# A change to a kernel

A Trainium2 kernel in raw Bass. Each change is traced through the code before it is run; then its result is given, and at the end why.

## The inputs

From the reference program:

~~~python
kernel_name = 'mk_flamingo_gated_d1_seqx_r4_f5d648'
~~~

The reference program's inputs, by name, type and shape:

~~~text
x: float32 [4, 512, 256]
ctx_2048: float32 [4, 512, 512]
g_xattn: float32 [1]
g_ffn: float32 [1]
L0_xattn_w_qkv: float32 [768, 256]
L0_xattn_w_proj: float32 [256, 256]
L0_xattn_b_proj: float32 [256]
L0_ffn_router_w: float32 [256, 8]
L0_ffn_w1: float32 [8, 256, 1024]
L0_ffn_w2: float32 [8, 1024, 256]
L0_ffn_bias: float32 [1, 1, 256]
~~~

## The kernel

This version passes the check below. Parts that the changes do not touch are left out, as marked.

~~~python
from contextlib import ExitStack
import concourse.bass as bass
from concourse import mybir
ALU = mybir.AluOpType
ACT = mybir.ActivationFunctionType
F32 = mybir.dt.float32
F32R = mybir.dt.float32r
BF16 = mybir.dt.bfloat16
U32 = mybir.dt.uint32
I32 = mybir.dt.int32
AX_X = mybir.AxisListType.X
P = 128
B, T, C = 4, 512, 256
H, D = 16, 16
TC = 512
NKEY = TC + T
KT = NKEY // P
QT = T // P
G, HG = 4, 4
NGROUP = B * G
E, F, TOPK = 8, 1024, 2
EW = 32
NTOK = B * T
CAP = NTOK // E
SLOTS = TOPK * CAP
NSLOT = E * SLOTS
ROW = C + TOPK + 1
NPART = 3
PAIRS = [(0, 0), (0, 1), (0, 2), (1, 0), (1, 1), (2, 0)]
KROWS = len(PAIRS) * D
AROWS = KROWS + NPART
EPS = 1e-5
ROOT_SEED = 1597463007.0
NEWTON = 3
NORM_LINKS = 7 + 3 * NEWTON
NOBODY = 1 << 20
DROPPED = 1 << 16
SLOTS_PER_GROUP = 16
STEPS = NGROUP * SLOTS_PER_GROUP
PERIOD = G * SLOTS_PER_GROUP
LEAD = 24
TURN = PERIOD - LEAD
UNITS_AFTER = {B - 2: (2, 2, 2, 2, 2), B - 1: (2, 2, 2, 4, 4)}
NP = 4
# ... lines 45 to 69 left out
ROUTE_AT = {7: ["attn_t0"], 8: ["attn_t1"], 10: ["proj0"], 11: ["stats0"], 12: ["proj1"],
# ... lines 71 to 74 left out
LAST_EARLY = {STEPS - 23: "last_t0", STEPS - 19: "last_proj0", STEPS + 2: "last_proj_2", STEPS + 6: "last_proj_3"}
LAST_ROUTE_AT = {7: ["last_t1"], 8: ["last_proj1", "variance"] + ["newton"] * NEWTON + ["norm0", "norm1"],
                 9: ["last_x1_t"], 10: ["router", "router_t", "softmax", "top2", "expert_of", "ranks", "scatter"]}
SHARED = ("last_t0", "last_t1", "turn_out", "turn_max", "attn_t0", "attn_t1", "proj0", "proj1", "x1_t0", "x1_t1", "router", "router_t",
          "ranks")
TURNS = 2 * G + 9
class Tally:
    def __init__(self):
        self.n, self.reg, self.per = 0, None, 0
    def step(self, m=1):
        self.n += m
    def at(self, d=0):
        return self.n + d if self.reg is None else self.reg * self.per + (self.n + d)
    def begin(self, reg, per):
        self.reg, self.per, self.n0 = reg, per, self.n
    def end(self, turns):
        assert self.n - self.n0 == self.per, (self.n - self.n0, self.per)
        self.n, self.reg = self.n0 + self.per * turns, None
def build(nc, x_in, ctx_kT, ctx_v, g_x, g_f, w_qkvT, w_projT, b_proj, router_w, w1, w2, bias, out):
    stack = ExitStack()
    phase1 = ExitStack()
    phase2 = ExitStack()
    def sb(name, shape, dt, where=stack):
        return where.enter_context(nc.sbuf_tensor(name, shape, dt))
    def sem(name):
        return stack.enter_context(nc.semaphore(name))
    with stack:
# ... lines 102 to 108 left out
        tanh_g = sb("tanh_g", [P, 2], F32)
        b_row = sb("b_row", [P, C], F32)
        bias_row = sb("bias_row", [P, C], F32)
        x_sb = sb("x_sb", [P, B * QT, C], F32)
# ... lines 113 to 115 left out
        meanvar = sb("meanvar", [P, B * QT, 2], F32)
        rstd = sb("rstd", [P, B * QT], F32)
        var = sb("var", [P, B * QT], F32)
        held_p = sb("held_p", [P, 10], F32)
        held = sb("held", [P, 2], F32)
# ... lines 121 to 127 left out
        o_natT = sb("o_natT", [P, 2, T], F32, phase1)
        w_p = sb("w_p", [P, 2, C], F32, phase1)
        w_r = sb("w_r", [P, 2, EW], F32, phase1)
        lgT = sb("logits_T", [P, P], F32, phase1)
        xd = sb("xd", [P, QT, ROW], F32, phase1)
        x1T = sb("x1T", [P, 2, T], F32, phase1)
        rden = sb("rden", [P, QT, HG], F32, phase1)
        mx = sb("mx", [P, 2, SLOTS_PER_GROUP], F32, phase1)
        neg_m = sb("neg_m", [SLOTS_PER_GROUP, P], F32, phase1)
        neg_parts = sb("neg_parts", [SLOTS_PER_GROUP, NPART, P], BF16, phase1)
        lmax = sb("lmax", [P, QT], F32, phase1)
        lshift = sb("lshift", [P, QT, E], F32, phase1)
        lexp = sb("lexp", [P, QT, E], F32, phase1)
# ... lines 141 to 146 left out
        hot_sum = sb("hot_sum", [P, TOPK * E], F32, phase1)
        carry = sb("carry", [P, TOPK * E], BF16, phase1)
        pos = sb("pos", [P, QT, TOPK * E], F32, phase1)
        over = sb("over", [P, QT, TOPK * E], F32, phase1)
        slot_f = sb("slot_f", [P, QT, TOPK], F32, phase1)
        slot_u = sb("slot_u", [P, QT, TOPK], U32, phase1)
        parts = sb("parts", [P, NPART, 4, T], BF16, phase1)
        c_parts = sb("c_parts", [P, NPART, 2, T], BF16, phase1)
        empty = sb("empty", [P, ROW], F32, phase1)
        with ExitStack() as early:
            xn = sb("xn", [P, QT, C], F32, early)
            xnT = sb("xnT", [P, 2, T], F32, early)
            w_qkv = sb("w_qkv", [P, 2, 3 * C], F32, early)
            qk = sb("qk", [P, 4, T], F32, early)
            ctxk = sb("ctxk", [P, 2, T], F32, early)
        pexp = [sb(f"pexp{i}", [P, HG, T], F32, phase1) for i in range(NP)]
        phase1.close()
        w1_p = [[sb(f"w1_{h}0", [P, 2, F], F32R, phase2) for h in ("hi", "lo")]]
        w2_p = [[sb(f"w2_{h}0", [P, F // P, C], F32R, phase2) for h in ("hi", "lo")]]
        w1_raw.append(sb("w1_raw1", [P, 2, F], F32, phase2))
        w2_raw.append(sb("w2_raw1", [P, F // P, C], F32, phase2))
# ... lines 168 to 176 left out
        ps = stack.enter_context(nc.psum_tensor("ps", [P, 8, 512], F32))
        q_dram = nc.dram_tensor("q_parts", (B, NPART, C, T), BF16, kind="Internal").ap()
        k_dram = nc.dram_tensor("k_parts", (B, NPART, C, NKEY), BF16, kind="Internal").ap()
        slot_dram = nc.dram_tensor("slot_rows", (NSLOT, ROW), F32, kind="Internal").ap()
        chain_v, chain_p = sem("chain_v"), sem("chain_p")
# ... lines 182 to 189 left out
        parts_done, cparts_done = [sem("q_parts_done"), sem("k_parts_done")], sem("cparts_done")
        parts_out, cparts_out = [sem("q_parts_stored"), sem("k_parts_stored")], sem("cparts_stored")
        xb_done = sem("xb_done")
# ... lines 193 to 196 left out
        st_ready, exp_done = sem("scores_ready"), sem("exp_done")
        pv_done, o_copied = sem("pv_done"), sem("o_copied")
        v_set = sem("v_set")
        misc_ready, misc_free = sem("misc_ready"), sem("misc_free")
        shift_done = sem("shift_parts_done")
        x1_done, xd_done = sem("x1_done"), sem("xd_done")
        last_ready, x1T_done = sem("last_ready"), sem("x1T_done")
        lexp_done, hot_done, slot_done = sem("lexp_done"), sem("hot_done"), sem("slot_done")
        res_done, res_out, scattered = sem("residual_done"), sem("residual_stored"), sem("scattered")
        w_raw_in = [sem(f"w_raw_in{i}") for i in range(2)]
        xe_in = [sem(f"xe_in{i}") for i in range(2)]
        xeT_ready, xeT_done = sem("xeT_ready"), sem("xeT_done")
        w_hi, w1_lo, w2_lo = sem("w_hi"), sem("w1_lo"), sem("w2_lo")
# ... lines 210 to 212 left out
        xd_free = sem("xd_free")
        def bank(i, n=1):
            return ps[:, i, :] if n == 1 else ps[:, i:i + n, :]
        def pieces(x):
            flat = x[:, :, :].rearrange("p a b -> p (a b)")
            return [flat[:, 0:F], flat[:, F:2 * F]]
        def scores_bank(c, j):
            return bank(j if c > STEPS - LEAD and c % 2 else 4 + j)
        MISC = bank(7)
        SPE = SLOTS // P
        FT = F // P
        def run_steps(eng, steps, tallies, turn=TURN):
            steps(0, turn)
            with eng.Fori(0, B - 1) as i:
                for t, per in tallies:
                    t.begin(i, per)
                steps(turn, turn + PERIOD, i)
                for t, per in tallies:
                    t.end(B - 1)
            steps(turn + PERIOD * (B - 1), STEPS + PERIOD)
# ... lines 233 to 236 left out
            def load_ctxk(b):
                sp.wait_ge(cparts_done, b + 1)
                sp.dma_start(ctxk[:, :, :], ctx_kT[b].rearrange("(m p) t -> p m t", p=P)).then_inc(ctxk_in, 16)
            def store_ctx(b):
                sp.wait_ge(cparts_done, b + 2)
                for i in range(NPART):
                    sp.dma_start(k_dram[b, i, :, 0:TC].rearrange("(m p) t -> p m t", p=P),
                                 c_parts[:, i, :, :]).then_inc(cparts_out, 16)
                if b + 1 < B:
                    load_ctxk(b + 1)
            def store_qk(b):
                for half, dram in enumerate((q_dram[b], k_dram[b, :, :, TC:NKEY])):
                    sp.wait_ge(parts_done[half], b + 2)
                    for i in range(NPART):
                        sp.dma_start(dram[i].rearrange("(m p) t -> p m t", p=P),
                                     parts[:, i, 2 * half:2 * half + 2, :]).then_inc(parts_out[half], 16)
            def wait_stored(b):
                sp.wait_ge(cparts_out, 3 * 16 * (b + 2))
                for half in range(2):
                    sp.wait_ge(parts_out[half], 3 * 16 * (b + 2))
            def fill_slots(piece):
                n = NSLOT // P // 4
                sp.wait_ge(empty_done, 1)
                sp.dma_start(slot_dram.rearrange("(n p) c -> p n c", p=P)[:, piece * n:(piece + 1) * n, :],
                             empty[:, :].rearrange("p (o c) -> p o c", o=1).to_broadcast([P, n, ROW])) \
                    .then_inc(empty_out, 16)
            def shift_rows(g):
                sp.wait_ge(shift_done, shifts.at())
                for i in range(NPART):
                    sp.dma_start(q6[KROWS + i:KROWS + i + 1, HG * g:HG * (g + 1), :]
                                 .rearrange("o h (q t) -> o (h q) t", t=P),
                                 neg_parts[:, i, :]).then_inc(shift_in[g], 16)
            def load_weights(e, k):
                sp.dma_start(w1_raw[k][:, :, :], w1[bass.ds(e, 1)].rearrange("a (k p) f -> p (a k) f", p=P)) \
                    .then_inc(w_raw_in[k], 16)
                sp.dma_start(w2_raw[k][:, :, :], w2[bass.ds(e, 1)].rearrange("a (k p) c -> p (a k) c", p=P)) \
                    .then_inc(w_raw_in[k], 16)
            def load_rows(e, k):
                sp.dma_start(xe[k][:, :, :], slot_dram[bass.ds(e * SLOTS, SLOTS), :]
                             .rearrange("(s p) c -> p s c", p=P)).then_inc(xe_in[k], 16)
            def load_group(b, g):
                for r, (pq, pk) in enumerate(PAIRS):
                    sp.dma_start(q6[r * D:(r + 1) * D, HG * g:HG * (g + 1), :],
                                 q_dram[bass.ds(b, 1), pq, HG * D * g:HG * D * (g + 1), :]
                                 .rearrange("a (h d) t -> d (a h) t", d=D)).then_inc(qk_in[g], 16)
                    sp.dma_start(k6[r * D:(r + 1) * D, HG * g:HG * (g + 1), :],
                                 k_dram[bass.ds(b, 1), pk, HG * D * g:HG * D * (g + 1), :]
                                 .rearrange("a (h d) t -> d (a h) t", d=D)).then_inc(qk_in[g], 16)
# ... lines 285 to 323 left out
            def steps(c0, c1, i=0):
                for c in range(c0, c1):
                    for what, n in steps_at(c):
                        if what == "scores":
                            st.step(2)
                        elif what == "load":
                            sp.wait_ge(st_ready, st.at(-4))
                            load_group(i + n // G, n % G)
                        elif what == "turn_max":
                            shifts.step()
                            shift_rows(n % G)
# ... lines 335 to 341 left out
            def reload(n, k):
                sp.wait_ge(w1_lo, n * 2 + 2)
                sp.wait_ge(w2_lo, n * 2 + 2)
                load_weights(n + 2, k)
                sp.wait_ge(y_done, (n + 1) * SPE + 2)
                load_rows(n + 2, k)
# ... lines 348 to 352 left out
        def _(pool):
            link_n = Tally()
            def link(ins):
                ins.then_inc(chain_p, 1)
                link_n.step()
                pool.wait_ge(chain_p, link_n.at())
            def touch(k):
                return pool.tensor_tensor(held_p[:, k:k + 1], held_p[:, 9:10], held_p[:, 9:10], ALU.mult)
            def hold(k):
                touch(k).then_inc(chain_p, 1)
                link_n.step()
            def copy(dst, src):
                names = {2: "p (a) -> p a", 3: "p (a b) -> p a b", 4: "p (a b c) -> p a b c"}[len(src.shape)]
                units = {k: 1 for k in "abc"[:len(src.shape) - 2]}
                one = held_p[0:src.shape[0], 9:10].rearrange(names, **units)
                return pool.tensor_tensor(dst, src, one.to_broadcast(list(src.shape)), ALU.mult)
            def spread(row, n):
                return row[:, :].rearrange("p (o c) -> p o c", o=1).to_broadcast([P, n, C])
# ... lines 371 to 391 left out
            def batch(b):
                pool.wait_ge(ctxk_in, (b + 1) * 16)
                pool.wait_ge(cparts_out, (b + 1) * (3 * 16))
                link(copy(c_parts[:, 0], ctxk[:, :, :]))
                link(pool.tensor_tensor(ctxk[:, :, :], ctxk[:, :, :], c_parts[:, 0], ALU.subtract))
                link(copy(c_parts[:, 1], ctxk[:, :, :]))
                pool.tensor_tensor(c_parts[:, 2], ctxk[:, :, :], c_parts[:, 1], ALU.subtract) \
                    .then_inc(cparts_done, 1)
            pv, turn, rt = Tally(), Tally(), Tally()
            def set_v(b, g):
                for half in range(2):
                    ins = copy(
                        v_ones[:, half * QT:(half + 1) * QT, HG * g:HG * (g + 1), 0:D],
                        v_stash[:, half, bass.ds(b, 1), :, HG * D * g:HG * D * (g + 1)]
                        .rearrange("p o t (h d) -> p (o t) h d", d=D))
                ins.then_inc(v_set, 1)
            def cut_max():
                pool.wait_ge(misc_free, turn.at())
                link(copy(neg_parts[:, 0, :], neg_m[:, :]))
                link(pool.tensor_tensor(neg_m[:, :], neg_m[:, :], neg_parts[:, 0, :], ALU.subtract))
                link(copy(neg_parts[:, 1, :], neg_m[:, :]))
                pool.tensor_tensor(neg_parts[:, 2, :], neg_m[:, :], neg_parts[:, 1, :], ALU.subtract) \
                    .then_inc(shift_done, 1)
            def last_part(b):
                pool.wait_ge(middle_done, b + 1)
                pool.tensor_tensor(parts[:, 2, 0:2, :], qk[:, 0:2, :], parts[:, 1, 0:2, :], ALU.subtract) \
                    .then_inc(parts_done[0], 1)
# ... lines 419 to 437 left out
            pool.wait_ge(xn_done, B)
            pool.tensor_tensor(x_sb[:, :, :], x_sb[:, :, :], spread(b_row, B * QT), ALU.add).then_inc(xb_done, 1)
            def cut_w1(n, k):
                for j, (lo, raw, hi) in enumerate(zip(pieces(w1_p[k][1]), pieces(w1_raw[k]), pieces(w1_p[k][0]))):
                    pool.wait_ge(w_hi, n * 4 + (j + 1))
                    pool.tensor_tensor(lo, raw, hi, ALU.subtract).then_inc(w1_lo, 1)
            def steps(c0, c1, i=0):
                for c in range(c0, c1):
                    for what, n in steps_at(c):
                        if what in SHARED:
                            turn.step()
                        if what == "norm1" and c >= STEPS:
                            cut_w1(0, 0)
                        if what == "values":
                            pv.step()
                        elif what == "set_v":
                            pool.wait_ge(pv_done, pv.at(-1 - 2 * KT))
                            set_v(i + n // G, n % G)
                        elif what == "turn_max":
                            pool.wait_ge(shift_in[(n - 1) % G], (i + ((n - 1) // G + 1)) * (16 * NPART))
                            cut_max()
                        elif what == "scatter":
                            rt.step()
                            pool.wait_ge(empty_out, 4 * 16)
                            pool.wait_ge(slot_done, rt.at())
                            hold(0)
                            for t in range(QT):
                                for k in range(TOPK):
                                    pool.indirect_dma_start(
                                        out=slot_dram, out_offset=bass.IndirectOffsetOnAxis(
                                            ap=slot_u[:, t, k:k + 1], axis=0),
                                        in_=xd[:, t, :], in_offset=None,
                                        bounds_check=NSLOT - 1, oob_is_err=False).then_inc(scattered, 16)
                            pool.wait_ge(xd_done, rt.at())
                            rows = x_sb[:, bass.ds(i * QT + n * QT, QT), :]
                            pool.tensor_tensor(rows, rows, spread(bias_row, QT), ALU.add).then_inc(res_done, 1)
                            pool.wait_ge(res_done, rt.at())
                            hold(1)
                            pool.dma_start(out[bass.ds(i * T + n * T, T), :].rearrange("(q p) c -> p q c", p=P),
                                           rows).then_inc(res_out, 16)
                            pool.wait_ge(scattered, rt.at() * (QT * TOPK * 16))
                            touch(2).then_inc(xd_free, 1)
            run_steps(pool, steps, [(pv, G * KT), (turn, TURNS), (rt, 1), (link_n, 3 * G + 2)])
            def add_rows(n, k):
                pool.wait_ge(tok_done, n + 1)
                link(touch(8))
                for s in range(SPE):
                    pool.wait_ge(y_done, n * SPE + (s + 3))
                    hold(3 + s)
                    pool.indirect_dma_start(
                        out=out, out_offset=bass.IndirectOffsetOnAxis(ap=tok_u[k][:, s:s + 1], axis=0),
                        in_=y_sb[k][:, s, :], in_offset=None, bounds_check=NTOK - 1, oob_is_err=False,
                        compute_op=ALU.add).then_inc(added, 16)
                pool.wait_ge(added, n * (SPE * 16) + SPE * 16)
                touch(7).then_inc(rows_added, 1)
# ... lines 493 to 503 left out
        @block.scalar
        def _(act):
            act.sem_inc(qkv_out, 6)
            act.sem_inc(h_out, 4)
            act.wait_ge(gate_in, 32)
            act.activation(tanh_g[:, :], gates[:, :], ACT.Tanh).then_inc(gates_done, 1)
            st, kt_n, turn, oc, rt, tmax = (Tally() for _ in range(6))
            def evict(dst, scale=1.0, src=MISC):
                turn.step()
                act.wait_ge(misc_ready, turn.at())
                return act.activation(dst, src, ACT.Copy, scale=scale).then_inc(misc_free, 1)
            def cut_high(n, k):
                act.wait_ge(w_raw_in[k], (n - k) * 16 + 32)
                for raw, part in ((w1_raw, w1_p), (w2_raw, w2_p)):
                    for hi, src in zip(pieces(part[k][0]), pieces(raw[k])):
                        act.activation(hi, src, ACT.Copy).then_inc(w_hi, 1)
            def turn_max():
                tmax.step()
                evict(neg_m[:, :], -1.0, MISC[0:SLOTS_PER_GROUP, 0:P])
            def project(b, last=False):
                for k in range(2):
                    act.wait_ge(xnT_ready, b * 2 + (k + 1))
                    act.activation(xnT[:, k, :], bank(6 + k), ACT.Copy).then_inc(xnT_done, 1)
                for j in range(2):
                    act.wait_ge(qkv_ready, b * 6 + (j + 1))
                    act.activation(v_stash[:, 1, bass.ds(b, 1), 2 * j:2 * j + 2, :].rearrange("p o t c -> p (o t c)"),
                                   bank(6 + j), ACT.Copy).then_inc(qkv_out, 1)
                for m in range(4):
                    if m % 2 == 0:
# ... lines 533 to 536 left out
                    act.activation(qk[:, m, :], bank(4 + m % 2), ACT.Copy, scale=scale)
                    act.activation(parts[:, 0, m, :], bank(4 + m % 2), ACT.Copy, scale=scale).then_inc(qkv_out, 1)
                    if m == 2:
                        act.wait_ge(high_done, b + 1)
                        act.activation(parts[:, 1, 0:2, :], qk[:, 0:2, :], ACT.Copy).then_inc(middle_done, 1)
                        if last:
                            turn_max()
# ... lines 544 to 546 left out
            def steps(c0, c1, i=0):
                for c in range(c0, c1):
                    for what, n in steps_at(c):
                        if what == "scores":
                            kt, pair = c % SLOTS_PER_GROUP // 2, c % 2
                            buf = pexp[kt % NP]
                            if pair == 0:
                                kt_n.step()
                                if c >= 2 * NP:
                                    act.wait_ge(pv_done, kt_n.at(-NP))
                            for j in range(2):
                                st.step()
                                act.wait_ge(st_ready, st.at())
                                act.activation(buf[:, 2 * pair + j, :], scores_bank(c, j), ACT.Exp).then_inc(exp_done, 1)
                        elif what == "copy_out":
                            oc.step()
                            act.wait_ge(pv_done, oc.at() * KT)
                            act.wait_ge(misc_ready, turn.at())
                            act.activation(o_t[:, :], bank(6), ACT.Copy).then_inc(o_copied, 1)
                        elif what == "turn_max":
                            act.wait_ge(shift_done, tmax.at())
                            turn_max()
                        elif what in ("attn_t0", "attn_t1"):
                            evict(o_natT[:, int(what[-1]), :])
                        elif what in ("last_t0", "last_t1"):
                            evict(o_natT[:, int(what[-1]), :])
                        elif what in ("x1_t0", "x1_t1"):
                            evict(x1T[:, int(what[-1]), :])
                        elif what == "router":
                            evict(lgT[:, :], src=MISC[:, 0:P])
                        elif what == "last_x1_t":
                            act.wait_ge(last_ready, 3)
                            act.activation(x1T[:, 0, :], bank(4), ACT.Copy).then_inc(x1T_done, 1)
                        elif what in SHARED:
                            turn.step()
                        elif what == "softmax":
                            rt.step()
                            act.wait_ge(misc_free, turn.at())
                            act.activation(lexp[:, :, :], lshift[:, :, :], ACT.Exp).then_inc(lexp_done, 1)
                        if what == "last_t1":
                            cut_high(0, 0)
            for half in range(2):
                act.wait_ge(parts_done[half], B + 1)
            act.wait_ge(cparts_done, B + 1)
            run_steps(act, steps, [(st, 2 * PERIOD), (kt_n, G * KT), (turn, TURNS), (oc, G), (rt, 1), (tmax, G)])
            def hidden(n):
                for f in range(FT):
                    act.wait_ge(h_ready, n * FT + (f + 1))
                    act.wait_ge(hid_done, n * FT + (f + 1))
                    act.activation(hid[:, f % 4, :], bank(2 + f % 4), ACT.Gelu_apprx_tanh).then_inc(h_out, 1)
                    act.wait_ge(h_out, n * FT + (f + 5))
                    act.activation(hid_p[0][:, f, :], hid[:, f % 4, :], ACT.Copy).then_inc(hhi_done, 1)
            hidden(0)
            with act.Fori(0, (E - 2) // 2) as j:
# ... lines 601 to 607 left out
        def _(dve):
            link_n = Tally()
            def link(ins):
                ins.then_inc(chain_v, 1)
                link_n.step()
                dve.wait_ge(chain_v, link_n.at())
            def hold():
                dve.tensor_copy(held[:, 0:1], held[:, 1:2]).then_inc(chain_v, 1)
                link_n.step()
            def x_row(b, t):
                return x_sb[:, bass.ds(b * QT + t, 1), :].rearrange("p o c -> p (o c)")
            def moments(slots, row):
                for t in slots:
                    ins = dve.bn_stats(stats[:, t, :], row(t))
                return ins
            def variance(slots):
                hold()
                for t in slots:
                    ins = dve.bn_aggr(meanvar[:, t, :], stats[:, t, :])
                link(ins)
                at = slice(slots[0], slots[-1] + 1)
                link(dve.tensor_scalar(var[:, at], meanvar[:, at, 1], EPS, None, ALU.add))
                link(dve.tensor_scalar(rstd[:, at].bitcast(I32), var[:, at].bitcast(I32), -0.5, ROOT_SEED,
                                       ALU.mult, ALU.add))
            def newton(slots):
                at = slice(slots[0], slots[-1] + 1)
                link(dve.scalar_tensor_tensor(out=root_t[:, at], in0=rstd[:, at], scalar=-0.5, in1=rstd[:, at],
                                              op0=ALU.mult, op1=ALU.mult))
                link(dve.tensor_tensor(root_t[:, at], root_t[:, at], var[:, at], ALU.mult))
                link(dve.scalar_tensor_tensor(out=rstd[:, at], in0=root_t[:, at], scalar=1.5, in1=rstd[:, at],
                                              op0=ALU.add, op1=ALU.mult))
            def normalise(dst, b, tiles, slot=0):
                for t in tiles:
                    ins = dve.tensor_scalar(dst[:, t, 0:C], x_row(b, t), meanvar[:, slot + t, 0:1],
                                            rstd[:, slot + t:slot + t + 1], ALU.subtract, ALU.mult)
                return ins
            def norms_of(slots):
                link(moments(slots, lambda t: x_sb[:, t, :]))
                variance(slots)
                for _ in range(NEWTON):
                    newton(slots)
            def cut_q(b):
                dve.wait_ge(qkv_out, b * 6 + 10)
                dve.tensor_tensor(qk[:, 0:2, :], qk[:, 0:2, :], parts[:, 0, 0:2, :], ALU.subtract) \
                    .then_inc(high_done, 1)
            def cut_k(b):
                dve.wait_ge(qkv_out, b * 6 + 12)
                x = qk[:, 2:4, :]
                link(dve.tensor_tensor(x, x, parts[:, 0, 2:4, :], ALU.subtract))
                link(dve.tensor_copy(parts[:, 1, 2:4, :], x))
                dve.tensor_tensor(parts[:, 2, 2:4, :], x, parts[:, 1, 2:4, :], ALU.subtract) \
                    .then_inc(parts_done[1], 1)
            unit, turn, rt = Tally(), Tally(), Tally()
            def row_max(u):
                unit.step()
                dve.wait_ge(s_ready, unit.at())
                group, j = u // SLOTS_PER_GROUP, u % SLOTS_PER_GROUP
                dve.reduce_max(mx[:, group % 2, j:j + 1], bank(2 * (u % 2), 2).rearrange("p a t -> p (a t)"),
                               AX_X).then_inc(max_done, 1)
            def normalise_next(b):
                for t in range(QT):
                    slot = b * QT + t
                    ins = dve.tensor_scalar(xn[:, t, :], x_row(b, t), at_slot(meanvar[:, :, 0], slot),
                                            at_slot(rstd, slot), ALU.subtract, ALU.mult)
                ins.then_inc(xn_done, 1)
            def at_slot(x, slot):
                return x[:, bass.ds(slot, 1)]
            def next_batch(b):
                dve.wait_ge(xnT_ready, (b + 1) * 2)
                normalise_next(b + 1)
# ... lines 678 to 705 left out
            def wait_turn():
                turn.step()
                dve.wait_ge(misc_ready, turn.at())
            def per_row(x, n, shape):
                return x.rearrange("p (q o) -> p q o", o=1).to_broadcast(shape)
            def steps(c0, c1, i=0):
                for c in range(c0, c1):
                    for what, n in steps_at(c):
                        if what == "max":
                            row_max(n)
                        elif what == "turn_out":
# ... lines 717 to 719 left out
                            g = n % G
                            dve.tensor_tensor(
                                o_nat[:, :, HG * D * g:HG * D * (g + 1)].rearrange("p q (h d) -> p q h d", d=D),
                                o4[:, :, :, 0:D],
                                rden[:, :, :].rearrange("p q (h o) -> p q h o", o=1).to_broadcast([P, QT, HG, D]),
                                ALU.mult).then_inc(misc_free, 1)
                        elif what in ("proj0", "proj1"):
                            wait_turn()
                            j = int(what[-1])
                            rows = x_sb[:, bass.ds((i + n) * QT + 2 * j, 2), :].rearrange("p o c -> p (o c)")
                            dve.wait_ge(xb_done, 1)
                            dve.scalar_tensor_tensor(out=rows, in0=MISC, scalar=tanh_g[:, 0:1], in1=rows,
                                                     op0=ALU.mult, op1=ALU.add).then_inc(misc_free, 1)
                        elif what == "last_proj1":
                            for j in range(2):
                                rows = x_sb[:, n * QT + 2 * j:n * QT + 2 * j + 2, :]
                                dve.wait_ge(last_ready, j + 1)
                                link(dve.scalar_tensor_tensor(out=rows, in0=bank(2 - 2 * j, 2)[:, :, 0:C], scalar=tanh_g[:, 0:1], in1=rows,
                                                              op0=ALU.mult, op1=ALU.add))
# ... lines 739 to 741 left out
                        elif what == "last_x1_t":
                            dve.wait_ge(last_ready, 4)
                            dve.tensor_copy(x1T[:, 1, :], bank(5)).then_inc(x1T_done, 1)
                            cut_w2(0, 0, 0)
                            cut_w2(0, 0, 1)
                        elif what in ("stats0", "stats1"):
                            dve.wait_ge(misc_free, turn.at())
                            hold()
                            half = int(what[-1])
                            ins = moments(range(2 * half, 2 * half + 2), lambda t: x_row(i + n, t))
                            if half:
                                link(ins)
                        elif what == "variance":
                            variance(range(QT))
                        elif what == "newton":
                            newton(range(QT))
                        elif what == "norm0":
                            rt.step()
                            dve.wait_ge(xd_free, rt.at())
                            normalise(xd, i + n, (0, 1))
                        elif what == "norm1":
                            normalise(xd, i + n, (2, 3)).then_inc(x1_done, 1)
                        elif what == "router_t":
                            wait_turn()
                            lg = MISC[:, 0:P].rearrange("p (q e) -> p q e", e=EW)[:, :, 0:E]
                            link(dve.tensor_reduce(lmax[:, :], lg, AX_X, ALU.max))
                            dve.tensor_tensor(lshift[:, :, :], lg, per_row(lmax[:, :], E, [P, QT, E]),
                                              ALU.subtract).then_inc(misc_free, 1)
                        elif what == "top2":
                            dve.wait_ge(lexp_done, rt.at())
                            link(dve.tensor_reduce(lsum[:, :], lexp[:, :, :], AX_X, ALU.add))
                            link(dve.reciprocal(lsum[:, :], lsum[:, :]))
# ... lines 774 to 794 left out
                        elif what == "ranks":
# ... lines 796 to 800 left out
                            dve.tensor_scalar(over[:, :, :], rk, float(CAP), float(DROPPED), ALU.is_ge, ALU.mult) \
                                .then_inc(misc_free, 1)
                            link(dve.tensor_reduce(hot_sum[:, :], hot[:, :, :].rearrange("p q n -> p n q"),
                                                   AX_X, ALU.add))
                            dve.wait_ge(misc_free, turn.at())
                            dve.tensor_tensor(carry[:, :], carry[:, :], hot_sum[:, :], ALU.add)
                            link(dve.tensor_tensor(pos[:, :, :], pos[:, :, :], over[:, :, :], ALU.add))
# ... lines 808 to 812 left out
                            turn.step()
            def cut_w2(n, k, j):
                dve.wait_ge(w_hi, n * 4 + (j + 3))
                dve.tensor_tensor(pieces(w2_p[k][1])[j], pieces(w2_raw[k])[j], pieces(w2_p[k][0])[j],
                                  ALU.subtract).then_inc(w2_lo, 1)
            turn.step()
            run_steps(dve, steps, [(unit, PERIOD), (turn, TURNS), (rt, 1),
                                   (link_n, G + NORM_LINKS + 1 + 8 + 4)])
            def cut_rows(n, k):
                for c in range(2):
                    dve.wait_ge(xeT_ready, n * 2 + (c + 1))
                    link(dve.tensor_copy(xeT[0][:, c, :], bank(c)))
                    dve.tensor_tensor(xeT[1][:, c, :], bank(c), xeT[0][:, c, :], ALU.subtract).then_inc(xeT_done, 1)
                dve.wait_ge(rows_added, n + 1)
                dve.tensor_copy(tok_u[k][:, :], xe[k][:, :, ROW - 1]).then_inc(tok_done, 1)
            def results(n, k):
                for s in range(SPE):
                    dve.wait_ge(y_ready, n * SPE + (s + 1))
                    w = C + s * P // CAP
                    dve.tensor_scalar(y_sb[k][:, s, :], bank(6 + s % 2)[:, 0:C], xe[k][:, s, w:w + 1], None,
                                      ALU.mult).then_inc(y_done, 1)
            def hidden(n, k, first=False):
                for f in range(FT):
                    dve.wait_ge(hhi_done, n * FT + (f + 1))
                    dve.tensor_tensor(hid_p[1][:, f, :], hid[:, f % 4, :], hid_p[0][:, f, :], ALU.subtract) \
                        .then_inc(hid_done, 1)
                    if f in (1, 3) and not first:
                        cut_w2(n, k, f // 2)
            cut_rows(0, 0)
            hidden(0, 0, first=True)
            def expert(n, k):
                cut_rows(n, k)
                results(n - 1, 1 - k)
                hidden(n, k)
# ... lines 847 to 854 left out
        def _(pe):
# ... lines 856 to 858 left out
            def max_scores(u, i=0):
                g, j = u // SLOTS_PER_GROUP, u % SLOTS_PER_GROUP
                head, qt = g % G * HG + j // QT, j % QT
                if j == 0:
                    pe.wait_ge(qk_in[g % G], (i + (g // G + 1)) * (2 * 16 * len(PAIRS)))
                if u >= 2:
                    pe.wait_ge(max_done, unit.at(-1))
                for half in range(2):
                    mm = pe.matmul(bank(2 * (u % 2) + half), q6[0:KROWS, head, qt * P:(qt + 1) * P],
                                   k6[0:KROWS, head, half * 512:(half + 1) * 512], start=True, stop=True)
                mm.then_inc(s_ready, 1)
                unit.step()
            def take_turn(u=None):
                if u is None:
                    pe.wait_ge(misc_free, turn.at())
                turn.step()
            def turn_max(g, first=False):
                pe.wait_ge(max_done, group_units(g))
                take_turn(0 if first else None)
                pe.transpose(MISC[0:SLOTS_PER_GROUP, 0:P], mx[:, g % 2, :], ident[:, :]).then_inc(misc_ready, 1)
            tm = Tally()
            def group_units(g):
                tm.step()
                return tm.at() * SLOTS_PER_GROUP
            def project(b, counts=()):
                def units(point):
                    if counts:
                        for _ in range(counts[point]):
                            max_scores(unit.n)
# ... lines 888 to 917 left out
            def steps(c0, c1, i=0):
                for c in range(c0, c1):
                    s = c % SLOTS_PER_GROUP
                    for what, n in steps_at(c):
# ... lines 922 to 990 left out
                        elif what in ("last_proj0", "last_proj_2", "last_proj_3", "last_proj1"):
                            if what in ("last_proj0", "last_proj1"):
                                pe.wait_ge(misc_free, turn.at())
                                pe.wait_ge(consts_in, 4 * 16)
                            else:
                                pe.wait_ge(exp_done, 2 * STEPS)
                            half = int(what == "last_proj1")
                            tiles = {"last_proj0": (0, 1), "last_proj1": range(QT)}.get(what, (int(what[-1]),))
                            for t in tiles:
                                mm = pe.matmul(bank((2 + t) % QT)[:, 0:C], o_natT[:, half, t * P:(t + 1) * P],
                                               w_p[:, half, :], start=(half == 0), stop=(half == 1))
                                if half and t % 2:
                                    mm.then_inc(last_ready, 1)
                        elif what == "last_x1_t":
                            pe.wait_ge(x1_done, rt.at())
                            for k in range(2):
                                for q in range(QT):
                                    mm = pe.transpose(bank(4 + k)[:, q * P:(q + 1) * P], xd[:, q, k * P:(k + 1) * P],
                                                      ident[:, :])
                                mm.then_inc(last_ready, 1)
                        elif what == "router":
# ... lines 1012 to 1019 left out
                        elif what == "router_t":
                            take_turn()
                            pe.transpose(MISC[:, 0:P], lgT[:, :], ident[:, :]).then_inc(misc_ready, 1)
                        elif what == "ranks":
                            take_turn()
# ... lines 1025 to 1033 left out
            def to_out(c):
                return -1 if c < STEPS else 0
            run_steps(pe, steps, [(unit, PERIOD), (st, 2 * PERIOD), (pv, G * KT), (turn, TURNS), (group, G),
                                  (rt, 1), (tm, G)])
            def rows(n, k):
                pe.wait_ge(xe_in[k], (n - k) * 8 + 16)
                for c in range(2):
                    for s in range(SPE):
                        mm = pe.transpose(bank(c)[:, s * P:(s + 1) * P], xe[k][:, s, c * P:(c + 1) * P], ident[:, :])
                    mm.then_inc(xeT_ready, 1)
            PASSES = [(0, 0), (0, 1), (1, 0)]
            def hidden(n, k):
                pe.wait_ge(w1_lo, n * 2 + 2)
                for f in range(FT):
                    pe.wait_ge(h_out, n * FT + (f + 1))
                    terms = [(c, a, b) for c in range(2) for a, b in PASSES]
                    for c, a, b in terms:
                        if f == 0 and (a, b) == PASSES[0]:
                            pe.wait_ge(xeT_done, n * 2 + (c + 1))
                        mm = pe.matmul(bank(2 + f % 4), w1_p[k][a][:, c, f * P:(f + 1) * P], xeT[b][:, c, :],
                                       start=(c, a, b) == terms[0], stop=(c, a, b) == terms[-1])
                    mm.then_inc(h_ready, 1)
            def results(n, k):
                pe.wait_ge(w2_lo, n * 2 + 2)
                for s in range(SPE):
                    pe.wait_ge(y_done, n * SPE + (s + 1))
                    terms = [(f, a, b) for f in range(FT) for a, b in PASSES]
                    for f, a, b in terms:
                        if s == 0 and (a, b) == PASSES[0]:
                            pe.wait_ge(hid_done, n * FT + (f + 5))
                        mm = pe.matmul(bank(6 + s % 2)[:, 0:C], hid_p[a][:, f, s * P:(s + 1) * P], w2_p[k][b][:, f, :],
                                       start=(f, a, b) == terms[0], stop=(f, a, b) == terms[-1])
                    mm.then_inc(y_ready, 1)
# ... lines 1067 to 1079 left out
_OUT = ((B, T, C), "float32")
def kernel(**inputs):
# ... lines 1082 to 1102 left out
    args = [nc.dram_tensor(k, v.shape, mybir.dt.from_np(v.dtype), kind="ExternalInput").ap()
            for k, v in arrays.items()]
    args.append(nc.dram_tensor("out", (NTOK, C), F32, kind="ExternalOutput").ap())
# ... lines 1106 to 1109 left out
~~~

## The check

Each version is built for the chip and then run in the instruction-level simulator with its race detector on. The run must end, and the outputs must be finite and agree with the reference within bounds. A version can fail by a data race, a semaphore race, a deadlock, NaN or inf, wrong values, a read of memory that it has not written, or a refusal by the build. The simulator fills memory that was never written with NaN and refuses most reads of bytes that still belong to an earlier tile.

## Change 1, to the kernel above

~~~diff
--- before.py
+++ after.py
@@ -131,6 +131,7 @@
         lgT = sb("logits_T", [P, P], F32, phase1)
         xd = sb("xd", [P, QT, ROW], F32, phase1)
         x1T = sb("x1T", [P, 2, T], F32, phase1)
+        shift = sb("shift", [P, QT], F32, phase1)
         rden = sb("rden", [P, QT, HG], F32, phase1)
         mx = sb("mx", [P, 2, SLOTS_PER_GROUP], F32, phase1)
         neg_m = sb("neg_m", [SLOTS_PER_GROUP, P], F32, phase1)
@@ -150,6 +151,8 @@
         over = sb("over", [P, QT, TOPK * E], F32, phase1)
         slot_f = sb("slot_f", [P, QT, TOPK], F32, phase1)
         slot_u = sb("slot_u", [P, QT, TOPK], U32, phase1)
+        with ExitStack() as early:
+            prj = sb("prj", [P, 2, T], F32, early)
         parts = sb("parts", [P, NPART, 4, T], BF16, phase1)
         c_parts = sb("c_parts", [P, NPART, 2, T], BF16, phase1)
         empty = sb("empty", [P, ROW], F32, phase1)
@@ -157,8 +160,10 @@
             xn = sb("xn", [P, QT, C], F32, early)
             xnT = sb("xnT", [P, 2, T], F32, early)
             w_qkv = sb("w_qkv", [P, 2, 3 * C], F32, early)
+            sb("to_third", [P, HG * T - 6 * C], F32, early)
+            ctxk = sb("ctxk", [P, 2, T], F32, early)
+            sb("to_fourth", [P, 2, T], F32, early)
             qk = sb("qk", [P, 4, T], F32, early)
-            ctxk = sb("ctxk", [P, 2, T], F32, early)
         pexp = [sb(f"pexp{i}", [P, HG, T], F32, phase1) for i in range(NP)]
         phase1.close()
         w1_p = [[sb(f"w1_{h}0", [P, 2, F], F32R, phase2) for h in ("hi", "lo")]]
@@ -200,6 +205,7 @@
         misc_ready, misc_free = sem("misc_ready"), sem("misc_free")
         shift_done = sem("shift_parts_done")
         x1_done, xd_done = sem("x1_done"), sem("xd_done")
+        root_done, x1_added = sem("root_done"), sem("x1_added")
         last_ready, x1T_done = sem("last_ready"), sem("x1T_done")
         lexp_done, hot_done, slot_done = sem("lexp_done"), sem("hot_done"), sem("slot_done")
         res_done, res_out, scattered = sem("residual_done"), sem("residual_stored"), sem("scattered")
@@ -448,6 +454,13 @@
                             turn.step()
                         if what == "norm1" and c >= STEPS:
                             cut_w1(0, 0)
+                        if what in ("proj0", "proj1"):
+                            half = int(what[-1])
+                            rows = x_sb[:, bass.ds((i + n) * QT + 2 * half, 2), :].rearrange("p o c -> p (o c)")
+                            pool.wait_ge(xb_done, 1)
+                            pool.wait_ge(misc_free, turn.at())
+                            hold(3 + half)
+                            pool.tensor_tensor(rows, rows, prj[:, half, :], ALU.add).then_inc(x1_added, 1)
                         if what == "values":
                             pv.step()
                         elif what == "set_v":
@@ -469,6 +482,7 @@
                                         in_=xd[:, t, :], in_offset=None,
                                         bounds_check=NSLOT - 1, oob_is_err=False).then_inc(scattered, 16)
                             pool.wait_ge(xd_done, rt.at())
+                            hold(5)
                             rows = x_sb[:, bass.ds(i * QT + n * QT, QT), :]
                             pool.tensor_tensor(rows, rows, spread(bias_row, QT), ALU.add).then_inc(res_done, 1)
                             pool.wait_ge(res_done, rt.at())
@@ -477,7 +491,7 @@
                                            rows).then_inc(res_out, 16)
                             pool.wait_ge(scattered, rt.at() * (QT * TOPK * 16))
                             touch(2).then_inc(xd_free, 1)
-            run_steps(pool, steps, [(pv, G * KT), (turn, TURNS), (rt, 1), (link_n, 3 * G + 2)])
+            run_steps(pool, steps, [(pv, G * KT), (turn, TURNS), (rt, 1), (link_n, 3 * G + 5)])
             def add_rows(n, k):
                 pool.wait_ge(tok_done, n + 1)
                 link(touch(8))
@@ -507,11 +521,11 @@
             act.sem_inc(h_out, 4)
             act.wait_ge(gate_in, 32)
             act.activation(tanh_g[:, :], gates[:, :], ACT.Tanh).then_inc(gates_done, 1)
-            st, kt_n, turn, oc, rt, tmax = (Tally() for _ in range(6))
+            st, kt_n, turn, oc, rt, tmax, nt = (Tally() for _ in range(7))
             def evict(dst, scale=1.0, src=MISC):
                 turn.step()
                 act.wait_ge(misc_ready, turn.at())
-                return act.activation(dst, src, ACT.Copy, scale=scale).then_inc(misc_free, 1)
+                return act.activation(dst, src, ACT.Identity, scale=scale).then_inc(misc_free, 1)
             def cut_high(n, k):
                 act.wait_ge(w_raw_in[k], (n - k) * 16 + 32)
                 for raw, part in ((w1_raw, w1_p), (w2_raw, w2_p)):
@@ -552,6 +566,11 @@
                             buf = pexp[kt % NP]
                             if pair == 0:
                                 kt_n.step()
+                                if c == 4:
+                                    act.wait_ge(cparts_done, B + 1)
+                                if c == 6:
+                                    act.wait_ge(parts_done[0], B + 1)
+                                    act.wait_ge(parts_done[1], B + 1)
                                 if c >= 2 * NP:
                                     act.wait_ge(pv_done, kt_n.at(-NP))
                             for j in range(2):
@@ -572,6 +591,21 @@
                             evict(o_natT[:, int(what[-1]), :])
                         elif what in ("x1_t0", "x1_t1"):
                             evict(x1T[:, int(what[-1]), :])
+                        elif what in ("proj0", "proj1"):
+                            evict(prj[:, int(what[-1]), :], scale=tanh_g[:, 0:1])
+                        elif what in ("norm0", "norm1"):
+                            if what == "norm0":
+                                nt.step()
+                                act.wait_ge(root_done, nt.at())
+                                act.wait_ge(xd_free, nt.at())
+                            if what == "norm0" or c < STEPS:
+                                for t in ((0, 1) if what == "norm0" else (2, 3)):
+                                    ins = act.activation(
+                                        xd[:, t, 0:C],
+                                        x_sb[:, bass.ds((i + n) * QT + t, 1), :].rearrange("p o c -> p (o c)"),
+                                        ACT.Identity, bias=shift[:, t:t + 1], scale=rstd[:, t:t + 1])
+                                if what == "norm1" or c >= STEPS:
+                                    ins.then_inc(x1_done, 1)
                         elif what == "router":
                             evict(lgT[:, :], src=MISC[:, 0:P])
                         elif what == "last_x1_t":
@@ -585,10 +619,8 @@
                             act.activation(lexp[:, :, :], lshift[:, :, :], ACT.Exp).then_inc(lexp_done, 1)
                         if what == "last_t1":
                             cut_high(0, 0)
-            for half in range(2):
-                act.wait_ge(parts_done[half], B + 1)
-            act.wait_ge(cparts_done, B + 1)
-            run_steps(act, steps, [(st, 2 * PERIOD), (kt_n, G * KT), (turn, TURNS), (oc, G), (rt, 1), (tmax, G)])
+            run_steps(act, steps, [(st, 2 * PERIOD), (kt_n, G * KT), (turn, TURNS), (oc, G), (rt, 1), (tmax, G),
+                                   (nt, 1)])
             def hidden(n):
                 for f in range(FT):
                     act.wait_ge(h_ready, n * FT + (f + 1))
@@ -657,7 +689,7 @@
                 link(dve.tensor_copy(parts[:, 1, 2:4, :], x))
                 dve.tensor_tensor(parts[:, 2, 2:4, :], x, parts[:, 1, 2:4, :], ALU.subtract) \
                     .then_inc(parts_done[1], 1)
-            unit, turn, rt = Tally(), Tally(), Tally()
+            unit, turn, rt, xa = (Tally() for _ in range(4))
             def row_max(u):
                 unit.step()
                 dve.wait_ge(s_ready, unit.at())
@@ -723,13 +755,6 @@
                                 o4[:, :, :, 0:D],
                                 rden[:, :, :].rearrange("p q (h o) -> p q h o", o=1).to_broadcast([P, QT, HG, D]),
                                 ALU.mult).then_inc(misc_free, 1)
-                        elif what in ("proj0", "proj1"):
-                            wait_turn()
-                            j = int(what[-1])
-                            rows = x_sb[:, bass.ds((i + n) * QT + 2 * j, 2), :].rearrange("p o c -> p (o c)")
-                            dve.wait_ge(xb_done, 1)
-                            dve.scalar_tensor_tensor(out=rows, in0=MISC, scalar=tanh_g[:, 0:1], in1=rows,
-                                                     op0=ALU.mult, op1=ALU.add).then_inc(misc_free, 1)
                         elif what == "last_proj1":
                             for j in range(2):
                                 rows = x_sb[:, n * QT + 2 * j:n * QT + 2 * j + 2, :]
@@ -745,7 +770,8 @@
                             cut_w2(0, 0, 0)
                             cut_w2(0, 0, 1)
                         elif what in ("stats0", "stats1"):
-                            dve.wait_ge(misc_free, turn.at())
+                            xa.step()
+                            dve.wait_ge(x1_added, xa.at())
                             hold()
                             half = int(what[-1])
                             ins = moments(range(2 * half, 2 * half + 2), lambda t: x_row(i + n, t))
@@ -757,10 +783,13 @@
                             newton(range(QT))
                         elif what == "norm0":
                             rt.step()
+                            dve.scalar_tensor_tensor(out=shift[:, :], in0=meanvar[:, 0:QT, 0], scalar=-1.0,
+                                                     in1=rstd[:, 0:QT], op0=ALU.mult, op1=ALU.mult) \
+                                .then_inc(root_done, 1)
+                        elif what == "norm1" and c >= STEPS:
                             dve.wait_ge(xd_free, rt.at())
-                            normalise(xd, i + n, (0, 1))
-                        elif what == "norm1":
-                            normalise(xd, i + n, (2, 3)).then_inc(x1_done, 1)
+                            hold()
+                            normalise(xd, n, (2, 3)).then_inc(x1_done, 1)
                         elif what == "router_t":
                             wait_turn()
                             lg = MISC[:, 0:P].rearrange("p (q e) -> p q e", e=EW)[:, :, 0:E]
@@ -816,7 +845,7 @@
                 dve.tensor_tensor(pieces(w2_p[k][1])[j], pieces(w2_raw[k])[j], pieces(w2_p[k][0])[j],
                                   ALU.subtract).then_inc(w2_lo, 1)
             turn.step()
-            run_steps(dve, steps, [(unit, PERIOD), (turn, TURNS), (rt, 1),
+            run_steps(dve, steps, [(unit, PERIOD), (turn, TURNS), (rt, 1), (xa, 2),
                                    (link_n, G + NORM_LINKS + 1 + 8 + 4)])
             def cut_rows(n, k):
                 for c in range(2):
@@ -1002,7 +1031,7 @@
                                 if half and t % 2:
                                     mm.then_inc(last_ready, 1)
                         elif what == "last_x1_t":
-                            pe.wait_ge(x1_done, rt.at())
+                            pe.wait_ge(x1_done, rt.at(1))
                             for k in range(2):
                                 for q in range(QT):
                                     mm = pe.transpose(bank(4 + k)[:, q * P:(q + 1) * P], xd[:, q, k * P:(k + 1) * P],
~~~

### Trace

1. The hunks in order.
 - `shift` [P,4] F32 (16 bytes a partition) joins phase1.
 - `prj` [P,2,512] F32 is opened and closed just before `parts`, so it lies under `parts`.
 - The early block gains fillers; `ctxk` moves ahead of `qk`.
 - Semaphores `root_done` and `x1_added` are added.
 - Pool gains the `proj` add, and `hold(5)` in `scatter`; its `link_n` period goes from 3G+2 to 3G+5.
 - Act: `evict` uses Identity, three pre-loop waits move to c == 4 and c == 6, and branches for `proj` and `norm` appear, with tally `nt`.
 - DVE loses its `proj` branch, waits on `x1_added` in `stats`, makes `shift` at `norm0`, and normalises tiles 2 and 3 only in the tail.
 - PE waits `x1_done` at `rt.at(1)` in `last_x1_t`.

2. Early overlay, in bytes. Each `pexp` is 4·512·4 = 8192. `xn` 4096 + `xnT` 4096 fill pexp0. `w_qkv` 6144 + `to_third` (2048−1536)·4 = 2048 fill pexp1. `ctxk` 4096 + `to_fourth` 4096 fill pexp2. `qk` 8192 is pexp3. The sum is 32768, equal to the four `pexp`, so nothing there grows; phase1 grows only by `shift`.

3. Are the moved waits late for some `pexp`? `buf = pexp[kt % NP]` with kt = c//2: c=0,1 write pexp0, c=2,3 pexp1, c=4 pexp2, c=6 pexp3. `xn`, `xnT` and `w_qkv` are read by PE transposes and matmuls, which precede the score matmuls behind `st_ready`; the Trainium skill states that MATMULs start and complete in program order. Before pexp2, `cparts_done` B+1 covers Pool's last read of `ctxk`. Before pexp3, both `parts_done` cover the last readers of `qk`: Pool's `last_part` and DVE's `cut_k`. The loop runs c = 40..103, so the tests c == 4 and c == 6 fire only once. What act does before c = 6 is only Exp work on finished buffers, and the projection waits for nothing that act issues after these points.

4. `prj` (4096 bytes) is `parts[:, 0]`. Could act's first `evict(prj...)` meet the DMA stores of `parts`? `parts_done` covers the engines, not SP's reads. SP's `wait_stored(b)` waits for `parts_out`; its call sites are left out. The printed `load` branch loads `i + n // G` from the loop with no store wait, and those loads read all later batches from `q_dram` and `k_dram`. The version that passes needs all stores waited on before such loads. Those loads then raise `qk_in`, PE waits on it in `max_scores`, and batch 0's route falls at c ≥ 64, where units (24 ahead) are already batch 1's. Hence act's first `prj` write follows the stores, by inference from the passing kernel's own need.

5. Counting turns. Act's `evict` steps once for `proj0` and once for `proj1`, where the `SHARED` arm stepped before, and adds one `misc_free` where DVE added it. DVE's removed branch stepped through `wait_turn()`. Who steps now? DVE has no printed branch for `attn_t0` or `turn_max` either, though `TURNS` = 4+4+9 = 17 includes them; the trailing `turn.step()` after an omitted line must be a general `SHARED` arm. `proj` now falls there, with `Tally.end` asserting 17.

6. Waits that left with DVE's block: `misc_ready`, `xb_done`, and implicitly the order for `x_sb`. Pool does `wait_ge(xb_done, 1)` and `wait_ge(misc_free, turn.at())`; `cut_max` uses the same count, taken after the step, for an act eviction. So `prj` is complete when Pool reads it. Pool's operands are SBUF F32 [P,512], legal there. Pool's link count gains hold(3), hold(4), hold(5) per batch: 3G+5. `held_p` has ten columns, so the indices fit.

7. `x1_added`: two per batch, `xa` period 2. Batch 0 stats0 waits 1, stats1 waits 2; batch 2 waits 5 and 6. The last batch does no `proj` on Pool and its route has no `stats`. May act overwrite `prj` for batch 1 while Pool still reads it for batch 0? Pool's add raises `x1_added`, DVE's stats1 waits for it, then raises `root_done`, on which act's batch 0 `norm0` waits before batch 1's `proj0`.

8. `tanh_g` is now read by act, which wrote it. Is it complete? DVE read it at the old batch 0 `proj0`, whose branch has no `gates_done` wait, so an earlier wait orders DVE after it, directly or through Pool's `xb_done`. Act then hears later signals of DVE and Pool (through `misc_ready` via PE, and `shift_done`) before its own `proj0`. The read is ordered.

9. `norm0`: DVE's `newton` ends in `link`, so `rstd` has landed; `meanvar` was linked too. `shift` = −mean·rstd, then `root_done`. Act waits `root_done` ≥ nt and `xd_free` ≥ nt, 1 to 4, the same counts as DVE's `rt`. Act computes x·rstd + shift with [P,1] bias and scale operands, which the Trainium skill allows for an ACTIVATE. Rewriting `shift` or `rstd` for the next batch comes after DVE's `router_t` `wait_turn()`, which follows PE, which followed `x1_done`.

10. DVE no longer waits `xd_free` in the loop, yet writes the weight columns of `xd` and `slot_u`. Act's `xd_free` wait leads to `x1_done`, PE, `misc_ready`, and DVE's `router_t`, all ahead of those writes. Pool's scatter reads act's columns through the same chain to `slot_done`. Pool's bias add into `x_sb` likewise follows act's read.

11. Tail. Act's `norm0` at c ≥ STEPS raises `x1_done` after tiles 0 and 1; DVE's `norm1` raises it after 2 and 3. Batches 0 to 2 give 3, so the total is 5. PE's old wait was B = 4; `rt.at(1)` is 5, met only by both. Could a late increment meet an older wait of ≤ 3? DVE's is after `last_ready`, and act's after `root_done`, both later than PE's batch 2 wait. In that tail i = 0, so `normalise(xd, n, ...)` equals the old i + n.

12. Does act's new block on `root_done` close a cycle? DVE's work before `norm0` needs PE units and Pool's add from the same or earlier events; those need act only for earlier work, such as evictions and Exps. `xd_free` needs the previous batch's scatter. `steps_at` is left out, but every printed dependency points backwards in the event order.

13. Values. Identity with immediate scale and zero bias gives what Copy gave; −1.0 stays exact. Splitting scale and add, and the fma form of the norm, move x1 by fp32 rounding only. A near-tie in the top two could flip, but that is remote. Phase2 weights overlay phase1 as before; `shift` displaces later tensors by a few bytes, and its last read and `prj`'s precede the `x1_done` chain.

14. No step ends in a failure. The riskiest new access is act's write of `prj` over `parts`, closed by SP's needed store wait ahead of its loads, whose call is unseen; the two-source `x1_done` is closed by `rt.at(1)`. The forecast is a pass, with a race on `parts` as the leading alternative.

Verdict before the run: it passes the check (chance of passing: 81 in 100).

### Result

The version failed with a data race.

~~~text
RaceCondition: Single-core race (core 0)
WRITE(held) without proper synchronization with prior op WRITE(held) which is DVE instruction #201, but this WRITE is only synchronized with DVE instructions through #200.
Prior Instruction I-2984 : DVE TensorCopy wait:S[x1_added]>=R[DVE_tmp_2981] out=[dt.float32@held_set:[[2, 128], [1, 1]]] in=[dt.float32@held_set+1:[[2, 128], [1, 1]]]  update:S[chain_v]++1
Current Instruction I-3014 : DVE TensorCopy wait:S[x1_added]>=R[DVE_tmp_3011] out=[dt.float32@held_set:[[2, 128], [1, 1]]] in=[dt.float32@held_set+1:[[2, 128], [1, 1]]]  update:S[chain_v]++1
~~~

## Trying a fix

Both instructions named are DVE `TensorCopy` writes of `held[:, 0:1]`, emitted by `hold()` under `wait:S[x1_added]`, so they are the copies in `stats0` and `stats1`. The prior write is DVE #201; the later one is synchronized only through #200. `hold()` raises `chain_v` but does not wait, and only `stats1` ends in `link(ins)`. The old `stats1` waited on `misc_free` at a count including DVE's own `proj1` update, issued after the first copy. The change moved `proj1` to act and Pool and replaced that wait with `dve.wait_ge(x1_added, xa.at())`, whose increments do not follow the first copy. A repair can order the second copy after the first. Waiting on `chain_v` at `link_n.at()` does so without another increment, whereas linking `stats0` would alter the period. Other printed `hold()` calls follow completed links.

~~~diff
--- before.py
+++ after.py
@@ -773,4 +773,5 @@
                             xa.step()
                             dve.wait_ge(x1_added, xa.at())
+                            dve.wait_ge(chain_v, link_n.at())
                             hold()
                             half = int(what[-1])
~~~

At `stats1`, `link_n.at()` includes the increment of the `stats0` copy, so the next write of `held` starts after it. All counted increments were issued earlier on DVE, hence no cycle arises, and neither the link period nor memory changes. The remaining risk is a fault hidden by the first race: act's `prj` write over `parts`, act's use of `tanh_g`, or the shared `x1_done`. Their printed chains look ordered, which makes a pass more likely. Chance of passing: 79 in 100.

The patched version passed the check.

The run confirms that the wait before `hold()` orders the two copies and adds no count; the patched version was not run on a chip. The patch cures the reported fault and keeps the whole change. The wait also stands in `stats0`, where the message asked for none, and no run tested it there alone. That `stats1` follows `proj1` rests on left-out lines of `ROUTE_AT`, a point the try did not mark as likely.

## Why change 1 failed

The deciding rule is the message's: a rewrite needs a wait or an explicit drain that covers the earlier write, even when both come from the same engine, PE's matmuls apart. Before the change, DVE's own `proj1` update of `misc_free`, issued after the first copy, gave that cover.

Likely only the checker objects: both copies write the same `held[:, 1:2]` value, and no printed line reads `held[:, 0:1]`. The patch then makes the order of the two copies certain, but likely changes no value.

The trace in hindsight. Step 6 was incomplete. It listed the waits that left with DVE's block as "`misc_ready`, `xb_done`, and implicitly the order for `x_sb`". Step 5 had noted that DVE's removed block raised `misc_free`, but step 6 did not follow that update to the wait in `stats1`.

Step 7 checked the `x1_added` counts, 1 and 2 for batch 0, and took correct counts as enough. It never set the replaced `dve.wait_ge(misc_free, turn.at())` beside the unchanged `hold()` below it, nor asked what that wait had ordered besides `x_sb`.

Step 6 also checked Pool's `held_p` only for column bounds. The patched version keeps those lines, so they drew no objection. Step 14's forecast of a pass was false, and its alternative, a race on `parts`, was not the fault either; the patched version leaves `prj` and those stores unchanged.

To carry over. When work moves to another engine and a wait changes semaphore, check whether the old count included the waiting engine's own increments, and which unlinked writes on that engine, dummy `hold()` writes included, those increments used to cover. Then check that the new wait, or another one, still covers them.
